# A change to a kernel

A Trainium2 kernel in raw Bass. Each change is traced through the code before it is run; then its result is given, and at the end why.

## The inputs

From the reference program:

~~~python
kernel_name = 'mk_vit_tower_postln_d1_tok_img1024_r4_1daa1b'
~~~

The reference program's inputs, by name, type and shape:

~~~text
x: float32 [32, 256, 64, 2]
L0_tok_log_dt: float32 [256]
L0_tok_inv_A_real: float32 [256, 64]
L0_tok_A_imag: float32 [256, 64]
L0_tok_B_ri: float32 [256, 64, 2]
L0_attn_time_decay: float32 [256]
L0_attn_time_first: float32 [256]
L0_attn_W_tm: float32 [256, 768]
L0_attn_g1: float32 [256]
L0_attn_b1: float32 [256]
L0_attn_tmk: float32 [1, 1, 256]
L0_attn_tmv: float32 [1, 1, 256]
L0_attn_tmr: float32 [1, 1, 256]
L0_attn_W_cm: float32 [256, 1024]
L0_attn_W_cp: float32 [1024, 256]
L0_attn_g2: float32 [256]
L0_attn_b2: float32 [256]
L0_attn_cmk: float32 [1, 1, 256]
L0_attn_cmr: float32 [1, 1, 256]
L0_ffn_w1_w: float32 [1024, 256]
L0_ffn_w1_s: float32 [1024]
L0_ffn_w2_w: float32 [1024, 256]
L0_ffn_w2_s: float32 [1024]
L0_ffn_h1_w: float32 [1024, 1024]
L0_ffn_h1_s: float32 [1024]
L0_ffn_h2_w: float32 [1024, 1024]
L0_ffn_h2_s: float32 [1024]
L0_ffn_w3_w: float32 [256, 1024]
L0_ffn_w3_s: float32 [256]
~~~

## The kernel

This version passes the check below. Parts that the changes do not touch are left out, as marked.

~~~python
from contextlib import ExitStack
import concourse.bass as bass
from concourse import mybir
F32 = mybir.dt.float32
I32 = mybir.dt.int32
F32R = mybir.dt.float32r
ALU = mybir.AluOpType
ACT = mybir.ActivationFunctionType
P = 128
NB = 32
T = 256
C = 256
NS = 64
F = 1024
NT = 8
CH = T // NT
TOK = NB * NT
CT = C // P
FT = F // P
LN = CT * NB
W9 = NT + 1
QP = T // 2
QC = NT // 2
QG = 32
HX = QC * 2 * 16
R16 = 16
LN_EPS = 1e-5
WKV_EPS = 1e-8
NEG_INF = -1e38
SIGMOID, LN_EXP, GELU, SILU = 2, 6, 10, 18
SPLIT = 12
PIECE = 1024
NPIECE = 22
RING = 4
NLO = 88
LO_H1, LO_H2, LO_W3 = 16, 48, 80
COLS = {}
# ... lines 38 to 41 left out
NCOL = sum(n for _, n in COLS.values())
class Line:
    def __init__(self, sem, steps):
        self.sem, self.steps, self.at = sem, steps, 0
    def step(self, name):
        assert self.steps[self.at] == name, (self.steps[self.at], name)
        self.at = (self.at + 1) % len(self.steps)
        return self.sem, 1
    def value(self, name, n):
        return len(self.steps) * n + self.steps.index(name) + 1
def after(eng, line, name, n):
    if not (isinstance(n, int) and n < 0):
        eng.wait_ge(line.sem, line.value(name, n))
def build(nc, c_in, log_dt, a_re, a_im, b_ri, par, w_tm, w_cs, w1, w2, h1, h2, w3, out, tpq, wlo):
    ctx = ExitStack()
    with ctx:
        def sb(name, shape, dt=F32, stack=ctx):
            return stack.enter_context(nc.sbuf_tensor(name, shape, dt))
        def sem(name):
            return ctx.enter_context(nc.semaphore(name))
# ... lines 62 to 109 left out
        EX = sb("EX", [P, 2, QP], stack=setup)
        EN = sb("EN", [P, 2, QP], stack=setup)
        EQ = sb("EQ", [P, 2, QP], stack=setup)
        EI = sb("EI", [P, 2, QP], I32, stack=setup)
        aim = sb("aim", [P, QP], stack=setup)
        Z = sb("Z", [P, 2, QP, 2, 4], stack=setup)
# ... lines 116 to 127 left out
        bank = [ctx.enter_context(nc.psum_tensor(f"bank{i}", [P, 512], F32)) for i in range(8)]
        S_ST, S_CP, S_A, S_G = 4, 5, 6, 7
        GATE = (S_CP, S_G)
        def col(name, k=0):
            at = COLS[name][0] + k
            return prm[:, at:at + 1]
        def one_minus(name, k):
            at = CT * ("tmk", "tmv", "tmr", "cmk", "cmr").index(name) + k
            return onem[:, at:at + 1]
        def cur(w):
            return w[..., 1:W9]
        def prv(w):
            return w[..., 0:NT]
        def half(w, h):
            return w[:, h * NB:(h + 1) * NB, :]
        def win(flat):
            return flat.rearrange("p c (b t) -> p (c b) t", t=NT)
        def win1(flat):
            return flat.rearrange("p (b t) -> p b t", t=NT)
        def both(ap):
            return ap.unsqueeze(1).broadcast_to([P, CT, TOK])
        def grid(v):
            return v.rearrange("p q (a b) -> p q a b", b=R16)
        def power(q0, ri, s, n=2):
            v = pq[:, ri, q0:q0 + n, s]
            return (v.unsqueeze(3) if s else v.unsqueeze(2)).broadcast_to([P, n, R16, R16])
        def split_to(u, part):
            return hb[:, part, u - 8] if 8 <= u < 16 else ha[:, u % 8 % 3, part]
# ... lines 156 to 186 left out
        g_pool = Line(sem("g_pool"), ["cb_re", "cb_im", "bd0", "bd1", "bd2", "bd3", "vt0", "vu0", "vt1", "vu1"])
# ... lines 188 to 190 left out
        a_act = Line(sem("a_act"), ["x_slot", "x", "sq", "kp0", "kp1", "vp0", "vp1", "rp0", "rp1", "lnv", "rstd",
                                    "sig", "d1", "d2", "lns", "ef1", "ef2"])
        a_vec = Line(sem("a_vec"), ["xc", "nt", "nv", "ny", "xn", "xg0", "xg1", "k0", "k1", "v0", "v1", "r0", "r1",
                                    "mc", "m", "d10", "d11", "sc", "s", "bb", "dl0", "dl1", "gm0", "gm1",
                                    "mn", "mx", "ev", "ac", "aa", "den", "n1", "n2", "n3", "rec0", "rec1", "y", "ry", "x1", "x1s"])
# ... lines 196 to 202 left out
        c_pool = Line(sem("c_pool"), [f"l{u}" for u in range(24)])
        c_pe = Line(sem("c_pe"), ["w0", "w1"] + [s for m in range(2, 8) for s in (f"w{m}", f"k{m-2}")] + ["k6", "k7"]
                    + ["h20", "h21", "h22", "y0", "y1", "y2", "h23"] + [f"y{m}" for m in range(3, 8)])
        c_act = Line(sem("c_act"), [f"s{m}" for m in range(8)] + [f"g1{m}" for m in range(8)]
                     + [f"g2{m}" for m in range(8)])
        c_vec = Line(sem("c_vec"), [s for m in range(8) for s in (f"g{m}", f"i{m}")] + [f"i{u}" for u in range(8, 24)]
                     + ["y0", "y1"])
# ... lines 210 to 222 left out
        def has(stage, n):
            lag = "ABCD".index(stage)
            return not isinstance(n, int) or 0 <= n - lag < CH
        def more(n):
            return not isinstance(n, int) or n + 1 < CH
        def chunk(dram, n):
            return dram[bass.ds(n, 1)].rearrange("o p x -> (o p) x")
        pieces = []
        for j, (w, W) in enumerate(((w1, W_1), (w2, W_2))):
            for c in range(CT):
                pieces.append((w[:, c], W[:, c],
# ... lines 234 to 239 left out
        for j in range(2):
            s = slice(4 * j, 4 * j + 4)
            pieces.append((w3[:, s].rearrange("p k x -> p (k x)"), W_3[:, s].rearrange("p k x -> p (k x)"),
                           wlo[LO_W3 + 4 * j:LO_W3 + 4 * j + 4].rearrange("m p x -> p m x"), C))
        assert len(pieces) == NPIECE
        def slot_value(q):
            return 16 * len(range(q, NPIECE, RING))
# ... lines 247 to 260 left out
        def _(eng):
# ... lines 262 to 302 left out
            def send_low(n, flag_reg, steps):
                with eng.If(flag_reg):
                    for step in steps:
                        for j, b in enumerate(low_blocks(step)):
                            pos = low_at[step] + j
                            if not (isinstance(n, int) and NLO * n + pos == 0):
                                eng.wait_ge(lo_used, NLO * n + pos)
                            eng.dma_start(lo_w[:].bitcast(F32), wlo[b]).then_inc(lo_in, 16)
            eng.wait_ge(su_vec, V0_DONE)
            eng.wait_ge(su_pool, CB0_DONE)
            load_a(0)
            flag_reg = None
            def stages(n, p):
                nonlocal flag_reg
                if has("A", n) and more(n):
                    load_a(n + 1)
                if has("B", n):
                    load_s(n - 1, 0)
                    load_s(n - 1, 1)
                if isinstance(n, int) and n == 2:
                    eng.wait_ge(fl_set, 1)
                    flag_reg = eng.value_load(flag_i[0:1, 0:1], min_val=0, max_val=1)
                    all_low()
                if has("C", n):
                    send_low(n - 2, flag_reg, c_pe.steps[:c_pe.steps.index("h21")])
                if has("B", n):
                    load_s(n - 1, 2)
                if has("C", n):
                    send_low(n - 2, flag_reg, ["h21"])
                if has("B", n):
                    load_s(n - 1, 3)
                if has("D", n):
                    after(eng, d_vec, "o", n - 3)
                    eng.dma_start(chunk(out, n - 3), hres[:, 1 - p].rearrange("p c n -> p (c n)")).then_inc(put_o[1 - p], 16)
                if has("C", n):
                    send_low(n - 2, flag_reg, c_pe.steps[c_pe.steps.index("h22"):])
            iterations(eng, stages)
            for p in range(2):
                eng.wait_ge(put_o[p], 8 * CH)
        @block.gpsimd
        def _(eng):
            k = 0
            def did(ins):
                nonlocal k
                k += 1
                ins.then_inc(su_pool, 1)
            did(eng.memset(mean_w[:], 1.0 / C))
            did(eng.memset(eps_c[:, 0:1], LN_EPS))
            did(eng.memset(eps_c[:, 1:2], WKV_EPS))
            did(eng.memset(bd[:], 0.0))
            eng.wait_ge(su_vec, BM_DONE)
            eng.wait_ge(ld_a, 16)
            q = QP - 1
            qc = QC - 1
            did(eng.tensor_tensor(cbt[:, 0, 0], cin[:, qc], bmode[:, q, 0:1].unsqueeze(2).broadcast_to([P, 2, NB]), ALU.mult))
            did(eng.tensor_tensor(cbt[:, 1, 0], cin[:, qc], bmode[:, q, 1:2].unsqueeze(2).broadcast_to([P, 2, NB]), ALU.mult))
            assert k == CB0_DONE
            for i in range(NPIECE):
                eng.wait_ge(w_hi, i + 1)
                eng.tensor_tensor(st[:, i % RING], st[:, i % RING], pieces[i][1], ALU.subtract).then_inc(w_lo, 1)
            eng.wait_ge(w_lo, NPIECE)
            eng.wait_ge(su_pool, k)
            s = slice(NS, P)
            did(eng.tensor_tensor(bd[s, 0, 0, NB:], cbt[s, 0, 0, 0], cbt[s, 1, 0, 1], ALU.add))
            did(eng.tensor_tensor(bd[s, 0, 1, NB:], cbt[s, 1, 0, 0], cbt[s, 0, 0, 1], ALU.subtract))
            assert k == BD0_DONE
            def g_modes(n):
                bre = bmode[:, bass.ds(QC * n, QC), 0:1]
                bim = bmode[:, bass.ds(QC * n, QC), 1:2]
                if isinstance(n, int) and n == 0:
                    eng.wait_ge(su_pool, BD0_DONE)
                after(eng, g_pool, "bd3", n - 1)
                eng.tensor_tensor(cbt[:, 0], cin[:], bre.unsqueeze(3).broadcast_to([P, QC, 2, NB]),
                                  ALU.mult).then_inc(*g_pool.step("cb_re"))
                eng.tensor_tensor(cbt[:, 1], cin[:], bim.unsqueeze(3).broadcast_to([P, QC, 2, NB]),
                                  ALU.mult).then_inc(*g_pool.step("cb_im"))
                after(eng, g_pool, "cb_im", n)
                after(eng, a_pe, "tok1", n - 1)
                if isinstance(n, int) and n == 0:
                    eng.wait_ge(su_pe, 1)
                for t in range(2):
                    s = slice(t * NS, (t + 1) * NS)
                    eng.tensor_tensor(bd[s, :, 0, t * NB:(t + 1) * NB], cbt[s, 0, :, 0], cbt[s, 1, :, 1],
                                      ALU.add).then_inc(*g_pool.step(f"bd{2 * t}"))
                    eng.tensor_tensor(bd[s, :, 1, t * NB:(t + 1) * NB], cbt[s, 1, :, 0], cbt[s, 0, :, 1],
                                      ALU.subtract).then_inc(*g_pool.step(f"bd{2 * t + 1}"))
                after(eng, g_pool, "bd3", n)
            def wait_a(n):
                eng.wait_ge(ld_a, 16 + 32 * (n + 1))
            def g_re(n, g):
                after(eng, g_vec, f"vw{1 - g}", n - 1 + g)
                if g == 0:
                    after(eng, d_pool, "sum_sq", n - 4)
                if isinstance(n, int) and n == 0:
                    eng.wait_ge(su_vec, V0_DONE)
                eng.tensor_tensor(grid(Vt[:]), power(2 * g, 1, 1), power(2 * g, 1, 0), ALU.mult).then_inc(*g_pool.step(f"vt{g}"))
            def g_im(n, g):
                after(eng, g_vec, f"vs{g}", n)
                eng.tensor_tensor(grid(Vt[:]), power(2 * g, 1, 1), power(2 * g, 0, 0), ALU.mult).then_inc(*g_pool.step(f"vu{g}"))
            def a_sum(n, p):
                after(eng, a_act, "x", n)
                after(eng, a_vec, "y", n - 1)
                if isinstance(n, int) and n == 0:
                    eng.wait_ge(su_vec, A0_DONE)
                eng.tensor_tensor(win1(hs1), cur(half(xw[:, p], 0)), cur(half(xw[:, p], 1)),
                                  ALU.add).then_inc(*a_pool.step("sum"))
            def a_sum_sq(n, p):
                after(eng, a_act, "sq", n)
                after(eng, a_pe, "mean", n)
                eng.tensor_tensor(hs1, sq1[:, 0], sq1[:, 1], ALU.add).then_inc(*a_pool.step("sum_sq"))
            def a_d2(n, p):
                after(eng, a_vec, "m", n)
                eng.tensor_tensor(cur(e2[:, 0]), cur(kw[:]), cur(mw[:]), ALU.subtract).then_inc(*a_pool.step("d2"))
            def b_sum(n, p):
                after(eng, a_vec, "x1s", n)
                if isinstance(n, int) and n == CH - 1:
                    eng.wait_ge(su_vec, X1_FIXED)
                after(eng, b_vec, "h", n - 1)
                eng.tensor_tensor(win1(hsB), cur(half(x1w[:, p], 0)), cur(half(x1w[:, p], 1)),
                                  ALU.add).then_inc(*b_pool.step("sum"))
            def b_sum_sq(n, p):
                after(eng, b_act, "sq", n)
                after(eng, b_pe, "mean", n)
                eng.tensor_tensor(hsB, sqB[:, 0], sqB[:, 1], ALU.add).then_inc(*b_pool.step("sum_sq"))
            def b_xx(n, p):
                after(eng, b_vec, "lo", n - 1)
                eng.tensor_tensor(win(x2[:]), cur(xw[:, p]), cur(x1w[:, p]), ALU.add).then_inc(*b_pool.step("xx"))
            def b_sum3(n, p):
                after(eng, b_vec, "x2", n)
                after(eng, b_pe, "cp3", n)
                eng.tensor_tensor(hsB, x2[:, 0], x2[:, 1], ALU.add).then_inc(*b_pool.step("sum3"))
            def b_sum_sq3(n, p):
                after(eng, b_act, "sq3", n)
                after(eng, b_pe, "mean3", n)
                eng.tensor_tensor(hsB, sqB[:, 0], sqB[:, 1], ALU.add).then_inc(*b_pool.step("sum_sq3"))
            def c_low(n, u):
                after(eng, c_vec, f"i{u}", n)
                eng.tensor_tensor(split_to(u, 1), gt[:, u % 2], split_to(u, 0), ALU.subtract).then_inc(*c_pool.step(f"l{u}"))
            def d_sum(n, p):
                after(eng, c_vec, "y1", n)
                after(eng, d_vec, "nv", n - 1)
                eng.tensor_tensor(hs4[:], hres[:, p, 0], hres[:, p, 1], ALU.add).then_inc(*d_pool.step("sum"))
            def d_sum_sq(n, p):
                after(eng, d_act, "sq", n)
                after(eng, d_pe, "mean", n)
                eng.tensor_tensor(hs4[:], sq4[:, 0], sq4[:, 1], ALU.add).then_inc(*d_pool.step("sum_sq"))
            wait_a(0)
            g_modes(0)
            g_re(0, 0)
            g_im(0, 0)
            g_re(0, 1)
            g_im(0, 1)
            def lows(n, a, b):
                if has("C", n):
                    for u in range(a, b):
                        c_low(n - 2, u)
            def stages(n, p):
                A, B, D = has("A", n), has("B", n), has("D", n)
                a, b, d = (n, p), (n - 1, 1 - p), (n - 3, 1 - p)
                if isinstance(n, int) and n == 2:
                    eng.wait_ge(fl_set, 1)
                    with eng.If(eng.value_load(flag_i[0:1, 0:1], min_val=0, max_val=1)):
                        for i in range(NPIECE):
                            eng.wait_ge(ld_p[i % RING], slot_value(i % RING) + 16 * (i // RING + 1))
                            eng.tensor_tensor(st[:, i % RING], st[:, i % RING], pieces[i][1], ALU.subtract).then_inc(w_lo, 1)
                if B:
                    b_sum(*b)
                if A:
                    a_sum(*a)
                if D:
                    d_sum(*d)
                if A and more(n):
                    wait_a(n + 1)
                    g_modes(n + 1)
                lows(n, 0, 2)
                if B:
                    b_sum_sq(*b)
                if D:
                    d_sum_sq(*d)
                lows(n, 2, 5)
                if A:
                    a_sum_sq(*a)
                lows(n, 5, 8)
                if A and more(n):
                    g_re(n + 1, 0)
                    g_im(n + 1, 0)
                lows(n, 8, 16)
                if A:
                    a_d2(*a)
                if B:
                    b_xx(*b)
                if A and more(n):
                    g_re(n + 1, 1)
                    g_im(n + 1, 1)
                lows(n, 16, 18)
                if B:
                    b_sum3(*b)
                lows(n, 18, 20)
                if B:
                    b_sum_sq3(*b)
                lows(n, 20, 24)
            iterations(eng, stages)
        @block.scalar
        def _(eng):
            k = 0
            def did(ins):
                nonlocal k
                k += 1
                ins.then_inc(su_act, 1)
            def tables(which):
                eng.add_instruction(mybir.InstLoadActFuncSet(
                    name=nc.get_next_instruction_name(), act_func_set_id=which,
                    engine=mybir.EngineType.Activation, ins=[], outs=[]))
            def load_piece(i):
                if i >= RING:
                    eng.wait_ge(w_nz, i - RING + 1)
                eng.dma_start(st[:, i % RING], pieces[i][0]).then_inc(ld_p[i % RING], 16)
            def any_low(i):
                eng.wait_ge(w_lo, i + 1)
                if i:
                    eng.wait_ge(w_nz, i)
                eng.activation(junk, st[:, i % RING], ACT.Abs, accum_out=flag[:, i:i + 1]).then_inc(w_nz, 1)
            for i in range(RING - 2):
                load_piece(i)
            for i in range(NPIECE):
                if i + RING - 2 < NPIECE:
                    load_piece(i + RING - 2)
                eng.wait_ge(ld_p[i % RING], 16 * (i // RING + 1))
                eng.activation(pieces[i][1], st[:, i % RING], ACT.Copy).then_inc(w_hi, 1)
                if i >= 1:
                    any_low(i - 1)
            any_low(NPIECE - 1)
            xw0 = xw[:, 1, :, NT]
            eng.wait_ge(su_pe, 1)
            did(eng.activation(xw0.rearrange("p (c b) -> p c b", c=CT),
                               bank[S_A][:, 0:2 * 2 * NB].rearrange("p (c t b) -> p c t b", c=2, t=2)[:, :, 1, :], ACT.Copy))
            assert k == X0_DONE
            eng.wait_ge(su_vec, XC0_DONE)
            did(eng.activation(sq1[:, :, 0:NB], xn[:, :, 0:NB], ACT.Square))
            assert k == SQ0_DONE
            eng.wait_ge(su_pe, 3)
            eng.wait_ge(su_pool, BD0_DONE)
            tables(LN_EXP)
            did(eng.activation(rs1[:, 0:NB], bank[S_ST][:, TOK:TOK + NB], ACT.Ln, bias=eps_c[:, 0:1]))
            eng.wait_ge(su_act, k)
# ... lines 548 to 552 left out
            def rstd(line, lnv, rst, n, dst, stat=S_ST):
                eng.activation(dst, bank[stat][:, TOK:2 * TOK], ACT.Ln, bias=eps_c[:, 0:1]).then_inc(*line.step(lnv))
                after(eng, line, lnv, n)
                eng.activation(dst, dst, ACT.Exp, scale=-0.5).then_inc(*line.step(rst))
            def a_x(n, p):
                after(eng, a_act, "rp1", n - 1)
                if isinstance(n, int) and n == 0:
                    eng.wait_ge(su_act, X0_DONE)
                eng.activation(xw[:, p, :, 0], xw[:, 1 - p, :, NT], ACT.Copy).then_inc(*a_act.step("x_slot"))
                after(eng, a_pe, "tok1", n)
                after(eng, b_pool, "xx", n - 2)
                src = bank[S_A][:].rearrange("p (c t b) -> p c t b", c=CT, b=NB)
                dst = cur(xw[:, p]).rearrange("p (c b) t -> p c t b", c=CT)
                eng.activation(dst, src, ACT.Copy).then_inc(*a_act.step("x"))
            def a_sq(n, p):
                after(eng, a_vec, "xc", n)
                eng.activation(sq1, xn[:], ACT.Square).then_inc(*a_act.step("sq"))
            def a_prev(n, p):
                after(eng, a_act, "x", n)
                after(eng, a_vec, "ry", n - 1)
                if isinstance(n, int) and n == 0:
                    eng.wait_ge(su_vec, A0_DONE)
                for name, w, tm in (("kp", kw, "tmk"), ("vp", vw, "tmv"), ("rp", rw, "tmr")):
                    for h in range(CT):
                        eng.activation(cur(half(w[:], h)), prv(half(xw[:, p], h)), ACT.Copy,
                                       scale=one_minus(tm, h)).then_inc(*a_act.step(f"{name}{h}"))
# ... lines 579 to 587 left out
                after(eng, a_vec, "s", n)
                eng.activation(t3[:], sw[:], ACT.Ln, bias=eps_c[:, 1:2]).then_inc(*a_act.step("lns"))
                after(eng, a_vec, "mx", n)
                eng.activation(cur(e1[:]), cur(e1[:]), ACT.Exp).then_inc(*a_act.step("ef1"))
                eng.activation(cur(e2[:]), cur(e2[:]), ACT.Exp, scale=-1.0).then_inc(*a_act.step("ef2"))
            def a_sig(n, p):
                after(eng, a_vec, "r1", n)
                eng.activation(cur(rw[:]), cur(rw[:]), ACT.Sigmoid).then_inc(*a_act.step("sig"))
            def b_sq(n, p):
                after(eng, b_vec, "xc", n)
                eng.activation(sqB, xn2[:], ACT.Square).then_inc(*b_act.step("sq"))
            def b_prev(n, p):
                after(eng, b_vec, "x2", n - 1)
                for h in range(CT):
                    eng.activation(win1(xpc[:, h]), prv(half(x1w[:, p], h)), ACT.Copy,
                                   scale=one_minus("cmk", h)).then_inc(*b_act.step(f"kp{h}"))
                for h in range(CT):
                    eng.activation(win1(rr[:, h]), prv(half(x1w[:, p], h)), ACT.Copy,
                                   scale=one_minus("cmr", h)).then_inc(*b_act.step(f"rp{h}"))
            def b_rstd(n, p):
                after(eng, b_pe, "var", n)
                rstd(b_act, "lnv", "rstd", n, rsB)
            def b_sig(n, p):
                after(eng, b_vec, "r1", n)
                eng.activation(rr[:], rr[:], ACT.Sigmoid).then_inc(*b_act.step("rr"))
            def b_sq3(n, p):
                after(eng, b_vec, "xc3", n)
                eng.activation(sqB, x2[:], ACT.Square).then_inc(*b_act.step("sq3"))
            def b_rstd3(n, p):
                tables(LN_EXP)
                after(eng, b_pe, "var3", n)
                rstd(b_act, "lnv3", "rstd3", n, rsB)
            def c_silu(n, m):
                after(eng, c_pe, f"w{m}", n)
                if m >= 2:
                    after(eng, c_vec, f"g{m - 2}", n)
                else:
                    after(eng, c_vec, f"g{m + 6}", n - 1)
                eng.activation(sil[:, m % 2], bank[GATE[m % 2]][:, 0:TOK], ACT.Silu,
                               scale=col("s1", m)).then_inc(*c_act.step(f"s{m}"))
            def c_gelu(n, layer, m):
                u = 8 * layer + m
                after(eng, c_pe, "k7" if layer == 1 else f"h2{m // 2}", n)
                gt_free(eng, n, u)
                eng.activation(gt[:, u % 2], bank[m // 2][:, (m % 2) * TOK:(m % 2 + 1) * TOK], ACT.Gelu,
                               scale=col("sh1" if layer == 1 else "sh2", m)).then_inc(*c_act.step(f"g{layer}{m}"))
            def d_sq(n, p):
                after(eng, d_vec, "xc", n)
                if has("A", n + 3):
                    after(eng, g_vec, "vw1", n + 3)
                eng.activation(sq4, hres[:, p], ACT.Square).then_inc(*d_act.step("sq"))
            def d_rstd(n, p):
                after(eng, d_pe, "var", n)
                rstd(d_act, "lnv", "rstd", n, rs4[:], S_A)
            def stages(n, p):
                A, B, Cc, D = has("A", n), has("B", n), has("C", n), has("D", n)
                a, b, d = (n, p), (n - 1, 1 - p), (n - 3, 1 - p)
                def silu(*tiles):
                    if Cc:
                        for m in tiles:
                            c_silu(n - 2, m)
                if A:
                    a_x(*a)
                if Cc:
                    tables(SILU)
                silu(0)
                if B:
                    b_sq(*b)
                silu(1)
                if D:
                    d_sq(*d)
                if B:
                    b_prev(*b)
                silu(2, 3)
                if B or D:
                    tables(LN_EXP)
                if B:
                    b_rstd(*b)
                if D:
                    d_rstd(*d)
                if Cc:
                    tables(SILU)
                silu(4)
                if A:
                    a_sq(*a)
                silu(5)
                if A:
                    a_prev(*a)
                silu(6, 7)
                if A:
                    a_rstd(*a)
                if Cc:
                    tables(GELU)
                    for m in range(8):
                        c_gelu(n - 2, 1, m)
                if A or B:
                    tables(SIGMOID)
                if A:
                    a_sig(*a)
                if B:
                    b_sig(*b)
                if A:
                    tables(LN_EXP)
                    a_exp(*a)
                if Cc:
                    tables(GELU)
                    for m in range(4):
                        c_gelu(n - 2, 2, m)
                if B:
                    b_sq3(*b)
                if Cc:
                    for m in range(4, 6):
                        c_gelu(n - 2, 2, m)
                if B:
                    b_rstd3(*b)
                if Cc:
                    tables(GELU)
                    for m in range(6, 8):
                        c_gelu(n - 2, 2, m)
            iterations(eng, stages)
        @block.vector
        def _(eng):
            k = 0
            def did(ins, then=None):
                nonlocal k
                k += 1
                ins.then_inc(su_vec, 1)
                eng.wait_ge(su_vec, k)
            eng.wait_ge(ld_w, 96)
            did(eng.tensor_scalar(bmode[:, :, 0], bmode[:, :, 0], 2.0, None, ALU.mult))
            did(eng.tensor_scalar(bmode[:, :, 1], bmode[:, :, 1], -2.0, None, ALU.mult))
            assert k == BM_DONE, k
            for i, name in enumerate(("tmk", "tmv", "tmr", "cmk", "cmr")):
                a = COLS[name][0]
                did(eng.tensor_scalar(onem[:, CT * i:CT * i + CT], prm[:, a:a + CT], -1.0, 1.0, ALU.mult, ALU.add))
            a = COLS["u"][0]
            did(eng.tensor_scalar(negu[:], prm[:, a:a + CT], -1.0, None, ALU.mult))
            magic = 12582912.0
            did(eng.tensor_scalar(EN[:], EX[:], 1.4426950408889634, magic, ALU.mult, ALU.add))
            did(eng.tensor_scalar(EN[:], EN[:], magic, None, ALU.subtract))
            did(eng.tensor_scalar(EN[:], EN[:], -126.0, 127.0, ALU.max, ALU.min))
            did(eng.scalar_tensor_tensor(EX[:], EN[:], -0.693359375, EX[:], ALU.mult, ALU.add))
            did(eng.scalar_tensor_tensor(EX[:], EN[:], 2.12194440054690583e-4, EX[:], ALU.mult, ALU.add))
            did(eng.tensor_scalar(EN[:], EN[:], 127.0, None, ALU.add))
            did(eng.tensor_copy(EI[:], EN[:]))
            did(eng.tensor_scalar(EI[:], EI[:], 23, None, ALU.logical_shift_left))
            did(eng.tensor_scalar(EQ[:], EX[:], 1.0 / 5040, None, ALU.mult))
            for c in (720, 120, 24, 6, 2, 1):
                did(eng.scalar_tensor_tensor(EQ[:], EQ[:], 1.0 / c, EX[:], ALU.add, ALU.mult))
            did(eng.scalar_tensor_tensor(EX[:], EQ[:], 1.0, EI[:].bitcast(F32), ALU.add, ALU.mult))
            dt, a, b = EX[:, 0], EX[:, 1], aim[:]
            did(eng.scalar_tensor_tensor(a, a, -0.5, dt, ALU.mult, ALU.mult))
# ... lines 740 to 824 left out
            def g_re(n, g):
                V = Vr[:, 2 * g:2 * g + 2]
                if g == 0:
                    eng.wait_ge(ld_a, 16 + 32 * (n + 1))
                    after(eng, a_pe, "tok1", n - 1)
                    if isinstance(n, int) and n == 0:
                        eng.wait_ge(su_pe, 1)
                eng.tensor_tensor(grid(V), power(2 * g, 0, 1), power(2 * g, 0, 0), ALU.mult).then_inc(*g_vec.step(f"vr{g}"))
                after(eng, g_pool, f"vt{g}", n)
                after(eng, g_vec, f"vr{g}", n)
                eng.tensor_tensor(V, V, Vt[:], ALU.subtract).then_inc(*g_vec.step(f"vs{g}"))
            def g_im(n, g):
                V = Vi[:, 2 * g:2 * g + 2]
                eng.tensor_tensor(grid(V), power(2 * g, 0, 1), power(2 * g, 1, 0), ALU.mult).then_inc(*g_vec.step(f"vi{g}"))
                after(eng, g_pool, f"vu{g}", n)
                after(eng, g_vec, f"vi{g}", n)
                eng.tensor_tensor(V, V, Vt[:], ALU.add).then_inc(*g_vec.step(f"vw{g}"))
# ... lines 842 to 849 left out
            def a_center(n, p):
                after(eng, a_pe, "mean", n)
                after(eng, a_pe, "kvr2", n - 1)
                x = cur(xw[:, p]).rearrange("p (c b) t -> p c b t", c=CT)
                m = win1(bank[S_ST][:, 0:TOK]).unsqueeze(1).broadcast_to([P, CT, NB, NT])
                eng.tensor_tensor(xn[:].rearrange("p c (b t) -> p c b t", t=NT), x, m, ALU.subtract).then_inc(*a_vec.step("xc"))
            def a_norm(n, p):
                after(eng, a_act, "rstd", n)
                newton(a_vec, n, rs1, hs1)
                eng.scalar_tensor_tensor(xn[:], xn[:], -0.5, both(rs1), ALU.mult, ALU.mult).then_inc(*a_vec.step("xn"))
                after(eng, a_vec, "xn", n)
                for h in range(CT):
                    eng.tensor_scalar(xn[:, h], xn[:, h], col("g1", h), col("b1", h), ALU.mult,
                                      ALU.add).then_inc(*a_vec.step(f"xg{h}"))
# ... lines 864 to 871 left out
            def flat(w):
                return w.rearrange("p l t -> p (l t)")
# ... lines 874 to 928 left out
            def b_center(n, p):
                after(eng, b_pe, "mean", n)
                after(eng, b_pe, "cm3", n - 1)
                x = cur(x1w[:, p]).rearrange("p (c b) t -> p c b t", c=CT)
                m = win1(bank[S_ST][:, 0:TOK]).unsqueeze(1).broadcast_to([P, CT, NB, NT])
                eng.tensor_tensor(xn2[:].rearrange("p c (b t) -> p c b t", t=NT), x, m, ALU.subtract).then_inc(*b_vec.step("xc"))
            def b_norm(n, p):
                after(eng, b_act, "rstd", n)
                newton(b_vec, n, rsB, hsB)
                eng.scalar_tensor_tensor(xn2[:], xn2[:], -0.5, both(rsB), ALU.mult, ALU.mult).then_inc(*b_vec.step("xn"))
                after(eng, b_vec, "xn", n)
                for h in range(CT):
                    eng.tensor_scalar(xn2[:, h], xn2[:, h], col("g2", h), col("b2", h), ALU.mult,
                                      ALU.add).then_inc(*b_vec.step(f"xg{h}"))
                after(eng, b_vec, "xg1", n)
                after(eng, b_act, "rp1", n)
                for h in range(CT):
                    eng.scalar_tensor_tensor(rr[:, h], xn2[:, h], col("cmr", h), rr[:, h], ALU.mult,
                                             ALU.add).then_inc(*b_vec.step(f"r{h}"))
# ... lines 948 to 968 left out
            def b_out(n, p):
# ... lines 970 to 974 left out
                after(eng, b_vec, "h", n)
                after(eng, c_pe, "w7", n - 1)
                eng.tensor_copy(hx[:, 0], hres[:, p]).then_inc(*b_vec.step("hi"))
                after(eng, b_vec, "hi", n)
                eng.tensor_tensor(hx[:, 1], hres[:, p], hx[:, 0], ALU.subtract).then_inc(*b_vec.step("lo"))
            def c_gate(n, m):
                after(eng, c_act, f"s{m}", n)
                gt_free(eng, n, m)
                eng.scalar_tensor_tensor(gt[:, m % 2], bank[GATE[m % 2]][:, TOK:2 * TOK], col("s2", m), sil[:, m % 2],
                                         ALU.mult, ALU.mult).then_inc(*c_vec.step(f"g{m}"))
                after(eng, c_vec, f"g{m}", n)
                c_high(n, m)
            def c_high(n, u):
                m = u % 8
                if 8 <= u < 16:
                    after(eng, c_act, f"g1{m}", n)
                    after(eng, c_pe, "h23", n - 1)
                elif u >= 16:
                    after(eng, c_act, f"g2{m}", n)
                    after(eng, c_pe, f"y{m - 3}" if m >= 3 else "k7", n)
                elif m >= 3:
                    after(eng, c_pe, f"k{m - 3}", n)
                else:
                    after(eng, c_pe, "y7", n - 1)
                eng.tensor_copy(split_to(u, 0), gt[:, u % 2]).then_inc(*c_vec.step(f"i{u}"))
            def c_res(n, p):
                after(eng, c_pe, "y7", n)
                for h in range(CT):
                    eng.scalar_tensor_tensor(hres[:, p, h], bank[S_G][:, h * TOK:(h + 1) * TOK], col("s3", h), hres[:, p, h],
                                             ALU.mult, ALU.add).then_inc(*c_vec.step(f"y{h}"))
            def d_center(n, p):
                after(eng, d_pe, "mean", n)
                eng.tensor_tensor(hres[:, p], hres[:, p], both(bank[S_A][:, 0:TOK]), ALU.subtract).then_inc(*d_vec.step("xc"))
            def d_out(n, p):
                after(eng, d_act, "rstd", n)
                newton(d_vec, n, rs4[:], hs4[:], stat=S_A)
                eng.scalar_tensor_tensor(hres[:, p], hres[:, p], -0.5, both(rs4[:]), ALU.mult,
                                         ALU.mult).then_inc(*d_vec.step("o"))
            def set_flag():
                eng.wait_ge(w_nz, NPIECE)
                eng.tensor_reduce(flag[:, NPIECE:NPIECE + 1], flag[:, 0:NPIECE], mybir.AxisListType.X,
                                  ALU.max).then_inc(w_nz, 1)
                eng.wait_ge(w_nz, NPIECE + 1)
                eng.tensor_scalar(flag[:, NPIECE:NPIECE + 1], flag[:, NPIECE:NPIECE + 1], 0.0, None,
                                  ALU.not_equal).then_inc(w_nz, 1)
                eng.wait_ge(fl_sum, 1)
                eng.tensor_scalar(flag[:, NPIECE + 1:], bank[S_G][:, 0:1], 0.0, None, ALU.not_equal).then_inc(w_nz, 1)
                eng.wait_ge(w_nz, NPIECE + 3)
                eng.tensor_copy(flag_i[:], flag[:, NPIECE + 1:]).then_inc(fl_set, 1)
            for g in range(2):
                g_re(0, g)
                g_im(0, g)
            def stages(n, p):
                nonlocal k
                A, B, Cc, D = has("A", n), has("B", n), has("C", n), has("D", n)
                a, b, c, d = (n, p), (n - 1, 1 - p), (n - 2, p), (n - 3, 1 - p)
                def gates(*tiles):
                    if Cc:
                        for m in tiles:
                            c_gate(n - 2, m)
                def highs(*tiles):
                    if Cc:
                        for u in tiles:
                            c_high(n - 2, u)
                if isinstance(n, int) and n == CH:
                    after(eng, a_vec, "x1s", CH - 1)
                    did(eng.tensor_copy(x1w[:, 1, :, NT], x1_first[:]))
                    assert k == X1_FIXED
                gates(0)
                if B:
                    b_center(*b)
                gates(1)
                if D:
                    d_center(*d)
                gates(2, 3)
                if B:
                    b_norm(*b)
                gates(4)
                if A:
                    a_center(*a)
                gates(5)
                if D:
                    d_out(*d)
                gates(6, 7)
                if A:
                    a_norm(*a)
                if B:
                    b_relu(n - 1, 0)
                if A and more(n):
                    g_re(n + 1, 0)
                if A:
                    a_mix(n, 0)
                highs(8, 9)
                if A and more(n):
                    g_im(n + 1, 0)
                if A:
                    a_mix(n, 1)
                highs(10, 11)
                if A:
                    a_mix(n, 2)
                highs(12, 13, 14, 15)
                if A:
                    wkv_max(*a)
                if B:
                    b_relu(n - 1, 1)
                if A and more(n):
                    g_re(n + 1, 1)
                if A:
                    wkv_sum(*a)
                if B:
                    b_relu(n - 1, 2)
                if A:
                    wkv_bb(*a)
                if B:
                    b_relu(n - 1, 3)
                if A:
                    wkv_aa(*a)
                highs(16, 17)
                if B:
                    b_res(*b)
                if A and more(n):
                    g_im(n + 1, 1)
                highs(18)
                if A:
                    wkv_num(*a)
                highs(19)
                if B:
                    b_center3(*b)
                highs(20, 21)
                if A:
                    wkv_rec(n, 0)
                if B:
                    b_out(*b)
                highs(22, 23)
                if A:
                    wkv_rec(n, 1)
                    wkv_out(*a)
                if Cc:
                    c_res(*c)
                if isinstance(n, int) and n == 1:
                    set_flag()
            iterations(eng, stages)
        @block.tensor
        def _(eng):
            def mm(out_, w, x, start, stop, **kws):
                return eng.matmul(out_, w, x, start=start, stop=stop, **kws)
            eng.wait_ge(su_vec, V0_DONE)
            eng.wait_ge(su_pool, BD0_DONE)
            for h in range(CT):
# ... lines 1124 to 1153 left out
            def mean(x, stat=S_ST):
                return mm(bank[stat][:, 0:TOK], mean_w[:], x, True, True)
            def var(x, stat=S_ST):
                return mm(bank[stat][:, TOK:2 * TOK], mean_w[:], x, True, True)
            def b_mean(n, p):
                after(eng, b_pool, "sum", n)
                after(eng, b_vec, "nv3", n - 1)
                if isinstance(n, int) and n == 0:
                    after(eng, a_vec, "nv", 0)
                mean(hsB).then_inc(*b_pe.step("mean"))
            def b_var(n, p):
                after(eng, b_pool, "sum_sq", n)
                var(hsB).then_inc(*b_pe.step("var"))
            def a_mean(n, p):
                after(eng, a_pool, "sum", n)
                after(eng, b_vec, "nv", n - 1)
                mean(hs1).then_inc(*a_pe.step("mean"))
            def a_var(n, p):
                after(eng, a_pool, "sum_sq", n)
                var(hs1).then_inc(*a_pe.step("var"))
            def d_mean(n, p):
                after(eng, d_pool, "sum", n)
                if has("A", n + 3):
                    after(eng, a_act, "x", n + 3)
                if has("B", n + 2):
                    after(eng, b_vec, "k7", n + 1)
                mean(hs4[:], S_A).then_inc(*d_pe.step("mean"))
            def d_var(n, p):
                after(eng, d_pool, "sum_sq", n)
                var(hs4[:], S_A).then_inc(*d_pe.step("var"))
# ... lines 1184 to 1190 left out
            def b_var3(n, p):
                after(eng, b_pool, "sum_sq3", n)
                var(hsB).then_inc(*b_pe.step("var3"))
            def a_kvr(n, p, j):
# ... lines 1195 to 1199 left out
                else:
                    after(eng, a_vec, "k1", n)
                for h in range(CT):
                    o = CT * j + h
# ... lines 1204 to 1207 left out
            def b_cm(n, i):
                if i == 0:
                    after(eng, b_vec, "xg1", n)
                    if has("A", n + 1):
                        after(eng, a_act, "x", n + 1)
                    after(eng, d_vec, "nv", n - 2)
                    after(eng, b_vec, "k7", n - 1)
                else:
                    after(eng, b_vec, f"k{2 * i - 1}", n)
                eng.wait_ge(ld_s[i % 2], 32 * n + 16 * (i // 2 + 1))
                for h in range(2):
                    for c in range(CT):
                        last = mm(bank[S_A][:, h * TOK:(h + 1) * TOK], wcs[:, i % 2, h, c * P:(c + 1) * P], xn2[:, c],
                                  c == 0, c == CT - 1)
                last.then_inc(*b_pe.step(f"cm{i}"))
# ... lines 1223 to 1255 left out
                    for c in range(CT):
                        low(n, f"w{m}", c, [(gate[:, j * TOK:(j + 1) * TOK], lo_w[:, j * P:(j + 1) * P], hx[:, 0, c])
                                            for j in range(2)])
                mm(*todo[-1], False, True, skip_group_check=True).then_inc(*c_pe.step(f"w{m}"))
            def c_k(n, m):
                after(eng, c_pool, f"l{m}", n)
                if m == 0:
                    after(eng, c_act, "g27", n - 1)
                todo = [(bank[o // 2][:, (o % 2) * TOK:(o % 2 + 1) * TOK], W_h1[:, m, o * P:(o + 1) * P], ha[:, m % 3, part],
                         m == 0 and o % 2 == 0 and part == 0)
                        for o in range(FT) for part in range(2)]
                for o, w, x, start in todo[:-1]:
                    mm(o, w, x, start, m == 7, skip_group_check=True)
                with eng.If(flag_reg):
                    for i in range(4):
                        low(n, f"k{m}", i, [(bank[i][:, j * TOK:(j + 1) * TOK], lo_w[:, j * P:(j + 1) * P], ha[:, m % 3, 0])
                                            for j in range(2)])
                o, w, x, _ = todo[-1]
                mm(o, w, x, False, m == 7, skip_group_check=True).then_inc(*c_pe.step(f"k{m}"))
            def c_h(n, i, between=None):
                after(eng, c_act, f"g1{2 * i + 1}", n)
                todo = [(bank[i][:, j * TOK:(j + 1) * TOK], W_h2[:, c, (2 * i + j) * P:(2 * i + j + 1) * P], hb[:, part, c], c)
                        for j in range(2) for c in range(FT) for part in range(2)]
                for q, (o, w, x, c) in enumerate(todo[:-1]):
                    if i == 0 and q < 2 * FT and q % 2 == 0:
                        after(eng, c_pool, f"l{8 + c}", n)
                    if q == 2 * FT and between:
                        between()
                    mm(o, w, x, q == 0, False, skip_group_check=True)
                with eng.If(flag_reg):
                    for c in range(FT):
                        low(n, f"h2{i}", c, [(bank[i][:, j * TOK:(j + 1) * TOK], lo_w[:, j * P:(j + 1) * P], hb[:, 0, c])
                                             for j in range(2)])
                o, w, x, _ = todo[-1]
                mm(o, w, x, False, True, skip_group_check=True).then_inc(*c_pe.step(f"h2{i}"))
            def c_y(n, m):
                after(eng, c_pool, f"l{16 + m}", n)
                todo = [(bank[S_G][:, h * TOK:(h + 1) * TOK], W_3[:, m, h * P:(h + 1) * P], ha[:, m % 3, part])
                        for h in range(CT) for part in range(2)]
                if m == 0:
                    if has("A", n + 2):
                        after(eng, a_vec, "v1", n + 2)
                    else:
                        after(eng, c_vec, "g7", n)
                for i, (o, w, x) in enumerate(todo[:-1]):
                    mm(o, w, x, m == 0 and i == 0, m == 7, skip_group_check=True)
                with eng.If(flag_reg):
                    low(n, f"y{m}", 0, [(bank[S_G][:, h * TOK:(h + 1) * TOK], lo_w[:, h * P:(h + 1) * P], ha[:, m % 3, 0])
                                        for h in range(CT)])
                mm(*todo[-1], False, m == 7, skip_group_check=True).then_inc(*c_pe.step(f"y{m}"))
            flag_reg = None
            def stages(n, p):
                nonlocal flag_reg
                A, B, Cc, D = has("A", n), has("B", n), has("C", n), has("D", n)
                a, b, d = (n, p), (n - 1, 1 - p), (n - 3, 1 - p)
                if isinstance(n, int) and n == 2:
                    after(eng, a_vec, "v1", 1)
                    eng.wait_ge(w_nz, NPIECE + 2)
                    mm(bank[S_G][:, 0:1], mean_w[:], flag[:, NPIECE:NPIECE + 1], True, True).then_inc(fl_sum, 1)
                    eng.wait_ge(fl_set, 1)
                    flag_reg = eng.value_load(flag_i[0:1, 0:1], min_val=0, max_val=1)
                def ffn(*steps):
                    if Cc:
                        for step in steps:
                            {"w": c_w, "k": c_k, "h": c_h, "y": c_y}[step[0]](n - 2, int(step[1]))
                ffn("w0")
                if B:
                    b_mean(*b)
                ffn("w1")
                if D:
                    d_mean(*d)
                ffn("w2", "k0", "w3", "k1")
                if B:
                    b_var(*b)
                if D:
                    d_var(*d)
                ffn("w4", "k2")
                if A:
                    a_mean(*a)
                ffn("w5", "k3", "w6", "k4")
                if A:
                    a_var(*a)
                ffn("w7", "k5", "k6")
                if B:
                    b_cm(n - 1, 0)
                ffn("k7")
                if A:
                    a_kvr(*a, 0)
                if A:
                    a_kvr(*a, 1)
                    a_kvr(*a, 2)
                if B:
                    b_cm(n - 1, 1)
                    b_cp(n - 1, 0)
                ffn("h0")
                if B:
                    b_cm(n - 1, 2)
                    b_cp(n - 1, 1)
                ffn("h1")
                if B:
                    b_cm(n - 1, 3)
                    b_cp(n - 1, 2)
                    b_cp(n - 1, 3)
                ffn("h2")
                if B:
                    b_mean3(*b)
                ffn("y0", "y1", "y2")
                if Cc:
                    c_h(n - 2, 3, (lambda: b_var3(*b)) if B else None)
                elif B:
                    b_var3(*b)
                ffn("y3", "y4", "y5")
                if A and more(n):
                    a_tok(n + 1, 0)
                    a_tok(n + 1, 1)
                ffn("y6", "y7")
            a_tok(0, 0)
            a_tok(0, 1)
            iterations(eng, stages)
BM_DONE = 2
CB0_DONE = 6
BD0_DONE = 8
X0_DONE, SQ0_DONE, RS0_DONE, SG0_DONE = 1, 2, 4, 5
_Z = BM_DONE + 5 + 1 + 9 + 6 + 1 + 11 + 28
TG_DONE = [_Z + 21, _Z + 43, _Z + 64, _Z + 85]
V0_DONE = TG_DONE[3] + 3 + 9 + 6
HS0_DONE = V0_DONE + 1
XC0_DONE = HS0_DONE + 1
HQ0_DONE = XC0_DONE + 1
XN0_DONE = HQ0_DONE + 3
R0_DONE = XN0_DONE + 12
A0_DONE = R0_DONE + 4
X1_FIXED = A0_DONE + 1
def kernel(**inputs):
    import numpy as np
    import concourse.bacc as bacc
    from concourse.bass_utils import run_bass_kernel_spmd
    a = {k: np.asarray(v) for k, v in inputs.items()}
    def turned(v, axis):
        return np.roll(v, -1, axis=axis)
    def modes(v):
        v = turned(v, 0).reshape(QP, 2, NS, -1)
        return np.ascontiguousarray(v.transpose(1, 2, 0, 3).reshape(P, QP, -1))
    def tiles(w):
        return np.ascontiguousarray(w.reshape(-1, P, w.shape[1]).transpose(1, 0, 2))
    x = turned(a["x"], 1).reshape(NB, CH, QC, 2, NS, 2)
    c_in = np.ascontiguousarray(x.transpose(1, 3, 4, 2, 5, 0).reshape(CH, P, QC * 2 * NB))
    cols = {"w": "attn_time_decay", "u": "attn_time_first", "tmk": "attn_tmk", "tmv": "attn_tmv", "tmr": "attn_tmr",
# ... lines 1404 to 1410 left out
    arrays = {
# ... lines 1412 to 1418 left out
        "w_cs": w_cs,
        "w1": tiles(a["L0_ffn_w1_w"].T),
        "w2": tiles(a["L0_ffn_w2_w"].T),
        "h1": tiles(a["L0_ffn_h1_w"].T),
        "h2": tiles(a["L0_ffn_h2_w"].T),
        "w3": tiles(a["L0_ffn_w3_w"].T),
    }
    nc = bacc.Bacc("TRN2", target_bir_lowering=False, num_devices=1)
    args = [nc.dram_tensor(k, v.shape, F32, kind="ExternalInput").ap() for k, v in arrays.items()]
    args.append(nc.dram_tensor("out", (CH, P, CT * TOK), F32, kind="ExternalOutput").ap())
    args.append(nc.dram_tensor("tpq", (CH, P, 2 * HX), F32, kind="Internal").ap())
    args.append(nc.dram_tensor("wlo", (NLO, P, C), F32, kind="Internal").ap())
# ... lines 1431 to 1435 left out
~~~

## The check

Each version is built for the chip and then run in the instruction-level simulator with its race detector on. The run must end, and the outputs must be finite and agree with the reference within bounds. A version can fail by a data race, a semaphore race, a deadlock, NaN or inf, wrong values, a read of memory that it has not written, or a refusal by the build. The simulator fills memory that was never written with NaN and refuses most reads of bytes that still belong to an earlier tile.

## Change 1, to the kernel above

~~~diff
--- before.py
+++ after.py
@@ -366,7 +366,7 @@
             did(eng.tensor_tensor(bd[s, 0, 0, NB:], cbt[s, 0, 0, 0], cbt[s, 1, 0, 1], ALU.add))
             did(eng.tensor_tensor(bd[s, 0, 1, NB:], cbt[s, 1, 0, 0], cbt[s, 0, 0, 1], ALU.subtract))
             assert k == BD0_DONE
-            def g_modes(n):
+            def g_products(n):
                 bre = bmode[:, bass.ds(QC * n, QC), 0:1]
                 bim = bmode[:, bass.ds(QC * n, QC), 1:2]
                 if isinstance(n, int) and n == 0:
@@ -376,6 +376,7 @@
                                   ALU.mult).then_inc(*g_pool.step("cb_re"))
                 eng.tensor_tensor(cbt[:, 1], cin[:], bim.unsqueeze(3).broadcast_to([P, QC, 2, NB]),
                                   ALU.mult).then_inc(*g_pool.step("cb_im"))
+            def g_modes(n):
                 after(eng, g_pool, "cb_im", n)
                 after(eng, a_pe, "tok1", n - 1)
                 if isinstance(n, int) and n == 0:
@@ -447,6 +448,7 @@
                 after(eng, d_pe, "mean", n)
                 eng.tensor_tensor(hs4[:], sq4[:, 0], sq4[:, 1], ALU.add).then_inc(*d_pool.step("sum_sq"))
             wait_a(0)
+            g_products(0)
             g_modes(0)
             g_re(0, 0)
             g_im(0, 0)
@@ -465,21 +467,24 @@
                         for i in range(NPIECE):
                             eng.wait_ge(ld_p[i % RING], slot_value(i % RING) + 16 * (i // RING + 1))
                             eng.tensor_tensor(st[:, i % RING], st[:, i % RING], pieces[i][1], ALU.subtract).then_inc(w_lo, 1)
+                if A:
+                    a_sum(*a)
                 if B:
                     b_sum(*b)
-                if A:
-                    a_sum(*a)
                 if D:
                     d_sum(*d)
+                lows(n, 0, 2)
+                if B:
+                    b_sum_sq(*b)
+                lows(n, 2, 3)
+                if D:
+                    d_sum_sq(*d)
+                lows(n, 3, 4)
                 if A and more(n):
                     wait_a(n + 1)
+                    g_products(n + 1)
                     g_modes(n + 1)
-                lows(n, 0, 2)
-                if B:
-                    b_sum_sq(*b)
-                if D:
-                    d_sum_sq(*d)
-                lows(n, 2, 5)
+                lows(n, 4, 5)
                 if A:
                     a_sum_sq(*a)
                 lows(n, 5, 8)
@@ -650,15 +655,15 @@
                     a_x(*a)
                 if Cc:
                     tables(SILU)
-                silu(0)
+                silu(0, 1)
                 if B:
                     b_sq(*b)
-                silu(1)
+                silu(2)
                 if D:
                     d_sq(*d)
                 if B:
                     b_prev(*b)
-                silu(2, 3)
+                silu(3, 4)
                 if B or D:
                     tables(LN_EXP)
                 if B:
@@ -667,11 +672,9 @@
                     d_rstd(*d)
                 if Cc:
                     tables(SILU)
-                silu(4)
+                silu(5)
                 if A:
                     a_sq(*a)
-                silu(5)
-                if A:
                     a_prev(*a)
                 silu(6, 7)
                 if A:
@@ -1040,22 +1043,22 @@
                     after(eng, a_vec, "x1s", CH - 1)
                     did(eng.tensor_copy(x1w[:, 1, :, NT], x1_first[:]))
                     assert k == X1_FIXED
-                gates(0)
+                gates(0, 1)
                 if B:
                     b_center(*b)
-                gates(1)
+                gates(2)
                 if D:
                     d_center(*d)
-                gates(2, 3)
+                gates(3, 4)
                 if B:
                     b_norm(*b)
-                gates(4)
+                gates(5)
                 if A:
                     a_center(*a)
-                gates(5)
+                gates(6)
                 if D:
                     d_out(*d)
-                gates(6, 7)
+                gates(7)
                 if A:
                     a_norm(*a)
                 if B:
@@ -1318,24 +1321,25 @@
                     if Cc:
                         for step in steps:
                             {"w": c_w, "k": c_k, "h": c_h, "y": c_y}[step[0]](n - 2, int(step[1]))
-                ffn("w0")
+                ffn("w0", "w1")
                 if B:
                     b_mean(*b)
-                ffn("w1")
+                ffn("w2", "k0")
                 if D:
                     d_mean(*d)
-                ffn("w2", "k0", "w3", "k1")
+                ffn("w3", "k1", "w4")
                 if B:
                     b_var(*b)
+                ffn("k2")
                 if D:
                     d_var(*d)
-                ffn("w4", "k2")
+                ffn("w5", "k3")
                 if A:
                     a_mean(*a)
-                ffn("w5", "k3", "w6", "k4")
+                ffn("w6", "k4", "w7", "k5")
                 if A:
                     a_var(*a)
-                ffn("w7", "k5", "k6")
+                ffn("k6")
                 if B:
                     b_cm(n - 1, 0)
                 ffn("k7")
~~~

### Trace

1. Hunks in order.
 - Pool: `g_modes` splits. `g_products` keeps the `cb_re`/`cb_im` products (cin, bmode, cbt); `g_modes` keeps the `bd` part.
 - Pool prologue: `g_products(0)` before `g_modes(0)`.
 - Pool stage: `a_sum` ahead of `b_sum`; l0, l1, `b_sum_sq`, l2, `d_sum_sq`, l3 now precede the mode work; l4 follows it. Buffers hs1, hsB, hs4, sqB, sq4, cbt, bd, ha.
 - ACT: silu 0,1 / `b_sq` / 2 / `d_sq`, `b_prev` / 3,4 / rstds / 5 / `a_sq`, `a_prev` / 6,7. Buffer sil, gate banks 5 and 7.
 - DVE: gates 0,1 / `b_center` / 2 / `d_center` / 3,4 / `b_norm` / 5 / `a_center` / 6 / `d_out` / 7.
 - PE: w0,w1 / `b_mean` / w2,k0 / `d_mean` / w3,k1,w4 / `b_var` / k2 / `d_var` / w5,k3 / `a_mean` / w6,k4,w7,k5 / `a_var` / k6 / `b_cm` 0 / k7. Banks 0-3 and 4-7.

2. Builder asserts on `Line.step`. `c_pe` begins w0,w1,w2,k0,w3,k1,w4,k2,w5,k3,w6,k4,w7,k5,k6,k7. The new PE order gives that sequence exactly. `c_act` still gets s0..s7, `c_vec` g0,i0..g7,i7, and `c_pool` l0,l1,l2,l3,l4,l5-7. `a_act` goes x_slot, x, sq, kp0: `a_sq` then `a_prev` matches. `g_pool` goes cb_re, cb_im, bd0..bd3, vt0: `g_products` then `g_modes`, matching. `a_pool`, `b_pool` and `d_pool` are separate lines, so swapping `a_sum` and `b_sum` disturbs none of them.

3. Split names. Does `g_modes` still use `bre` or `bim`? Its body reads only cbt and writes bd; both names are used only in `g_products`. The wait on `bd3` of n-1 stays before the overwrite of cbt. `after(eng, g_pool, "cb_im", n)` stays before cbt is read, and its value also covers cb_re. For n=0 the `BD0_DONE` wait is in `g_products` and the `su_pe` wait in `g_modes`. With ten steps, n=0 waits 2 on g_pool after two increments. Both calls occur once per chunk: 0 in the prologue, n+1 inside `A and more(n)`.

4. Stage 0 has A only. Pool: `a_sum(0)` waits `a_act` x, whose ACT instruction waits `tok1` of 0, which PE issues before `iterations`. Then mode work for 1 waits `tok1` of 0, already issued. Then `a_sum_sq(0)` waits sq and mean. PE runs `a_mean`, `a_var`; DVE `a_center`, `a_norm`; ACT `a_sq`, `a_prev`, `a_rstd`. Nothing points backwards on a queue.

5. Stage 1 has A(1), B(0). Does `a_sum(1)` ahead of `b_sum(0)` close a loop? It waits for x of 1 and `y` of 0. `y` of 0 is DVE stage 0. x of 1 waits `rp1` of 0 and `tok1` of 1, both from stage 0, and xx of -1 is skipped. It depends on nothing from `b_sum(0)`, so Pool proceeds. `b_sum(0)` then enables `b_mean`, `b_center`, `b_sq`, `b_sum_sq`, `b_var`, `b_rstd`, `b_norm`. `a_mean(1)` waits `b_vec` nv of 0, inside that chain.

6. Middle stage, n=4: A(4), B(3), C(2), D(1); first part. PE issues w0,w1; ACT s0,s1; DVE g0,i0,g1,i1. `b_mean(3)` waits Pool sum, which follows `a_sum(4)`: x of 4 is first on ACT and waits xx of 2 from stage 3. `b_center` comes after i1, and `b_sq` after s1. Pool l0,l1 need i0,i1, then `b_sum_sq` needs `b_sq` and `b_mean`. PE k0 needs l0, which Pool issues before any new square sum. This portion advances.

7. Second part. s2 follows `b_sq` on ACT and needs w2 and g0. g2 needs s2. `d_mean(1)` follows k0 and needs `d_sum` (y1 from the previous stage), x of 4, and k7 of b_vec chunk 2. `d_center` follows i2; `d_sq` follows s2 and also waits vw1 of 4, a previous-stage step. l2 needs i2, `d_sum_sq` needs `d_sq`. Could k1 be blocked by `d_sum_sq`? l1 was issued earlier. w4 and s4 need the bank and sil released by g2, which DVE issues before `d_center`. `b_var(3)` then has its sum_sq. k2 uses l2, ahead of `d_sum_sq`. `d_var` uses `d_sum_sq`.

8. Third part. i3 needs k0 and i4 needs k1; both precede `b_var` on PE, so DVE reaches `b_norm` without needing anything after it. `b_rstd` follows s4, `d_rstd` follows `d_var`. w5 needs the gate bank that g3 frees, and k3 needs l3, just after `d_sum_sq`. s5 leads to g5, whose i5 needs k2. `a_mean(4)` follows k3 and needs nv of b chunk 3, in `b_norm`. `a_center` follows g5/i5, `a_sq` follows s5.

9. The tightest new place: k5 on PE is now before `a_var`, while Pool issues l5 after `a_sum_sq`. Does l5 need `a_var`? `a_sum_sq` waits `a_act` sq and `a_pe` mean; mean is before k5. sq waits `a_center`, which waits mean and `kvr2` of 3. l5 itself waits i5, which sits before `a_center` on DVE. So k5 gets l5, then `a_var` runs. k4 needs l4, after the mode work, which, besides Pool's own `bd3` and `cb_im`, waits only a load and `tok1` of 4. The loading code is left out. w7 needs g5. i6 needs k3, i7 needs k4; g7 needs s7 after `a_prev`, whose waits are x of 4 and ry of 3. No later instruction on the same queue is required.

10. PSUM bank 4. `b_mean`, `b_center`, `b_var`, then the reads; `a_mean` still waits nv. `b_var` reaches `b_center` through sum_sq, sq and xc. `a_var` reaches `a_center` the same way. Bank 6: `d_mean` waits x and k7, `d_var` goes through `d_sum_sq` and `d_sq`, and `b_cm` 0 waits `d_vec` nv of its n-2. The later `d_out` still lies ahead of that nv wait without needing `b_cm`.

11. w1 now precedes `b_mean`, so it no longer gets an order on `x1s` and nv3 through `b_mean`. Bank 7's latest visible previous readers are `c_res` and `set_flag`. `c_res` comes after `x1s` in DVE order, so `b_mean`'s order behind `x1s` never covered it. Stage 2 waits v1 and `fl_set` before ffn. The waits in `c_w` are left out; nothing printed made w1 rely on `b_mean`.

12. Does `a_sum` lose a needed order by leaving `b_sum`'s wait on `x1s`? It writes hs1, and keeps `after(eng, a_vec, "y", n - 1)`. `ry`, `x1`, `x1s` may now overlap it. The storage of hs1 and the body of `wkv_out` are left out; the explicit wait names y as the last user. The xw slot it reads is guarded by x.

13. Vt and sq4: `g_re(n+1, 0)` waits `d_pool` sum_sq of n-3, now issued even earlier in the same stage, and `d_sq` waits vw1. Moving `b_sum_sq` ahead of the modes leaves its sq and mean waits. No Pool operand is in PSUM.

14. Tail: stage 8 has no A; `b_sum(7)` waits `X1_FIXED`, issued first on DVE. Stage 9 has C(7), D(6); stage 10 only D(7): `d_sum`, `d_mean`, `d_center`, `d_sq`, `d_sum_sq`, `d_var`, `d_rstd`, `d_out` form a straight chain. The SP wait on `o` follows the h21 sends; no step of that chain waits for that output.

15. Weighing: no cycle, lost wait or step mismatch was found. The riskiest new access is the hs1 write by an earlier `a_sum`, closed by its wait on y of n-1; the riskiest order is k5 before `a_var`, closed by `a_sum_sq` needing only sq and mean. The forecast is that the version passes, with left-out aliases as the remaining doubt.

Verdict before the run: it passes the check (chance of passing: 87 in 100).

### Result

The version passed the check.

## Why change 1 passed

A near version failed with a data race:

~~~text
RaceCondition: Serialization hazard (Pool instruction with Q7 core 4 reading SBUF partitions 64-79 then Pool instruction with Q7 core 0 reading SBUF partitions 64-79): the earlier instruction is Pool instruction #85 and engine Pool is only synchronized with Pool instructions through #84 when the current instruction issues; two Q7 cores both reading, or both writing, the same 16 SBUF partitions at the same time can corrupt data and hang the Pool engine (seen on trn2 hardware). Make the Pool engine wait for the earlier instruction's completion before it issues the current one.
Earlier instruction:
[cut]
~~~

From that version to this one:

~~~diff
--- before.py
+++ after.py
@@ -480,9 +480,8 @@
                 if D:
                     d_sum_sq(*d)
+                lows(n, 3, 4)
                 if A and more(n):
                     wait_a(n + 1)
                     g_products(n + 1)
-                lows(n, 3, 4)
-                if A and more(n):
                     g_modes(n + 1)
                 lows(n, 4, 5)
~~~

The place most easily broken is the step in `g_modes` from instructions on all 128 partitions to instructions starting at partition 64. For `t=1`, `s` is `slice(NS, P)`. Counted from that start, Q7 core 0 reads partitions 64-79, which core 4 reads in a full-partition instruction. The message states the rule: two cores must not read the same 16 partitions at once, so Pool must wait for the earlier instruction. The Trainium skill's GPSIMD reference adds that consecutive Pool instructions are no barrier between cores.

In this version `lows(n, 3, 4)` comes before `g_products(n + 1)`. The two products are the last full-partition instructions, and `after(eng, g_pool, "cb_im", n)` follows at once, so everything through `cb_im` is finished before the `bd` instructions. At the end, `after(eng, g_pool, "bd3", n)` protects the return to full-partition work.

The near version put `lows(n, 3, 4)` between products and modes. The wait still named `cb_im`, but l3 was newer. Likely #84 is `cb_im`, #85 is l3, and the instruction being issued is the first starting at 64, `bd2`. l3's own wait is on `c_vec`, which does not cover its completion.

On a chip. No chip run of this version is shown, and a pass in the simulator leaves that open.

The trace in hindsight. The forecast was right, but the deciding hazard was not examined. Step 3 names the protecting wait, `cb_im` "before cbt is read", only as a data dependency; no step considers which Q7 core reads which partitions. Step 15 therefore ranks the wrong places as riskiest.

Step 14 is false: "Stage 8 has no A; `b_sum(7)`", "Stage 9 has C(7), D(6); stage 10 only D(7)". `CH = T // NT` is 256 / 8 = 32, so stage 32 runs `b_sum(31)`, stage 33 has C(31), D(30), and stage 34 only D(31).

Steps 7, 8, 9, 11 and 12 rest partly on left-out code: `c_w`, `load_a`, `wkv_out`, the storage of hs1. The pass settles, for the simulator and for these inputs, the doubts about hs1 and about cycles.

To carry over. When Pool instructions are split or moved, check that before one whose operand starts at partition 64 Pool waits on the newest preceding full-partition Pool instruction; a wait naming an older one does not cover what was inserted after it.
